# Reordered PE schedule for the score and FFN phases, V evacuation moved to another engine, and restacking DMAs divided over two issuing queues

A Trainium2 kernel in raw Bass, reviewed for correctness before it was run.

## The reference

~~~python
import numpy as np
import jax
import jax.numpy as jnp
def _softmax(x, axis=-1):
    return jax.nn.softmax(x, axis=axis)
def _gelu(x):
    return jax.nn.gelu(x, approximate=True)
def _silu(x):
    return jax.nn.silu(x)
def _sigmoid(x):
    return jax.nn.sigmoid(x)
def _layernorm(x, axis=-1, eps=1e-05):
    m = jnp.mean(x, axis=axis, keepdims=True)
    v = jnp.var(x, axis=axis, keepdims=True)
    return (x - m) / jnp.sqrt(v + eps)
def _scatter_add(tgt, idx, src, axis=0):
    return tgt.at[idx].add(src)
def _segment_sum(src, seg, n):
    return jax.ops.segment_sum(src, seg, n)
kernel_name = 'mk_recurrent_d1_jaxref_r8_d03f1b'
def setup_inputs(seed: int=0):
    np.random.seed(seed)
    _w = jnp.asarray
    def _L0_attn_setup():
        import jax, jax.numpy as jnp
        import numpy as np
        B, SQ, H = (2, 256, 256)
        NH = 16
        HN = H // NH
        key = jax.random.key(seed)
        ks = jax.random.split(key, 6)
        query = jax.random.normal(ks[0], (B, SQ, H), dtype=jnp.float32)
        k_in = jax.random.normal(ks[1], (B, SQ, H), dtype=jnp.float32)
        v_in = jax.random.normal(ks[2], (B, SQ, H), dtype=jnp.float32)
        Wqkv = jax.random.normal(ks[3], (3 * H, H), dtype=jnp.float32) * (1.0 / np.sqrt(H))
        Wproj = jax.random.normal(ks[4], (H, H), dtype=jnp.float32) * (1.0 / np.sqrt(H))
        bproj = jnp.zeros((H,), dtype=jnp.float32)
        return {'query': query, 'key': k_in, 'value': v_in, 'Wqkv': Wqkv, 'Wproj': Wproj, 'bproj': bproj}
    _L0_attn_in = _L0_attn_setup()
    def _L0_ffn_setup():
        import jax, jax.numpy as jnp
        import numpy as np
        L, N, E, H, K = (256, 8, 256, 1024, 8)
        key = jax.random.key(seed)
        ks = jax.random.split(key, 6)
        return {'x': jax.random.normal(ks[0], (L, N, E), dtype=jnp.float32), 'proj1': jax.random.normal(ks[1], (H, E), dtype=jnp.float32) * 0.02, 'proj1_bias': jax.random.normal(ks[2], (H,), dtype=jnp.float32) * 0.02, 'proj2': jax.random.normal(ks[3], (E, H), dtype=jnp.float32) * 0.02, 'proj2_bias': jax.random.normal(ks[4], (E,), dtype=jnp.float32) * 0.02, 'gate_w': jax.random.normal(ks[5], (E, K), dtype=jnp.float32)}
    _L0_ffn_in = _L0_ffn_setup()
    _d = {'L0_attn_query': _L0_attn_in['query'], 'L0_attn_key': _L0_attn_in['key'], 'L0_attn_value': _L0_attn_in['value'], 'L0_attn_Wqkv': _L0_attn_in['Wqkv'], 'L0_attn_Wproj': _L0_attn_in['Wproj'], 'L0_attn_bproj': _L0_attn_in['bproj'], 'L0_ffn_proj1': _L0_ffn_in['proj1'], 'L0_ffn_proj1_bias': _L0_ffn_in['proj1_bias'], 'L0_ffn_proj2': _L0_ffn_in['proj2'], 'L0_ffn_proj2_bias': _L0_ffn_in['proj2_bias'], 'L0_ffn_gate_w': _L0_ffn_in['gate_w']}
    _x0 = _d['L0_attn_query']
    _d['L0_attn_query'] = jax.random.normal(jax.random.fold_in(jax.random.key(seed), 1), (4, 256, 256), dtype=_x0.dtype)
    del _x0
    return _d
def reference(L0_attn_query, L0_attn_key, L0_attn_value, L0_attn_Wqkv, L0_attn_Wproj, L0_attn_bproj, L0_ffn_proj1, L0_ffn_proj1_bias, L0_ffn_proj2, L0_ffn_proj2_bias, L0_ffn_gate_w):
    def _L0_attn_ref(query, key, value, Wqkv, Wproj, bproj):
        import jax, jax.numpy as jnp
        import numpy as np
        B, SQ, H = (2, 256, 256)
        NH = 16
        HN = H // NH
        b, sq, h = query.shape
        nh, hn = (NH, HN)
        norm = 1.0 / jnp.sqrt(jnp.asarray(hn, query.dtype))
        x = jnp.transpose(query, (1, 0, 2)).reshape(sq * b, h)
        mixed = x @ Wqkv.T
        mixed = mixed.reshape(sq, b, nh, 3, hn)
        q = mixed[..., 0, :]
        k = mixed[..., 1, :]
        v = mixed[..., 2, :]
        q = q.reshape(sq, b * nh, hn).transpose(1, 0, 2)
        k = k.reshape(sq, b * nh, hn).transpose(1, 0, 2)
        v = v.reshape(sq, b * nh, hn).transpose(1, 0, 2)
        attn = jnp.einsum('gqd,gkd->gqk', q, k) * norm
        attn = jax.nn.softmax(attn, axis=-1)
        ctx = jnp.einsum('gqk,gkd->gqd', attn, v)
        ctx = ctx.reshape(nh, b, sq, hn)
        ctx = jnp.transpose(ctx, (2, 1, 0, 3)).reshape(sq * b, h)
        out = ctx @ Wproj.T + bproj
        out = out.reshape(sq, b, h)
        return jnp.transpose(out, (1, 0, 2))
    def _L0_ffn_ref(x, proj1, proj1_bias, proj2, proj2_bias, gate_w):
        import jax, jax.numpy as jnp
        import numpy as np
        L, N, E, H, K = (256, 8, 256, 1024, 8)
        dst = jnp.argmax(jnp.einsum('lne,ek->lnk', x, gate_w), axis=-1)
        h = jax.nn.gelu(jnp.einsum('lne,he->lnh', x, proj1) + proj1_bias, approximate=False)
        out = jnp.einsum('lnh,eh->lne', h, proj2) + proj2_bias
        del dst
        return out
    x = L0_attn_query
    xn = _layernorm(x, axis=-1)
    s = _L0_attn_ref(xn, L0_attn_key, L0_attn_value, L0_attn_Wqkv, L0_attn_Wproj, L0_attn_bproj)
    g = _silu(_L0_ffn_ref(xn, L0_ffn_proj1, L0_ffn_proj1_bias, L0_ffn_proj2, L0_ffn_proj2_bias, L0_ffn_gate_w))
    x = x + s * g
    return x
_drawn_inputs = setup_inputs
def setup_inputs(seed=0):
    import zlib
    import numpy as np
    out = dict(_drawn_inputs(seed))
    spreads = {'L0_attn_bproj': (0.0, 2.0)}
    factors = {'L0_attn_Wqkv': 6.253,
     'L0_attn_Wproj': 6.218,
     'L0_ffn_proj1': 5.661,
     'L0_ffn_proj1_bias': 8.0,
     'L0_ffn_proj2': 4.859,
     'L0_ffn_proj2_bias': 8.0}
    for name, (base, spread) in spreads.items():
        noise = np.random.default_rng([zlib.crc32(name.encode()), seed]).standard_normal(out[name].shape)
        drawn = base * np.exp(spread * noise) if base else spread * noise
        out[name] = jnp.asarray(drawn.astype(out[name].dtype))
    for name, factor in factors.items():
        out[name] = (out[name] * factor).astype(out[name].dtype)
    return out
~~~

## The kernel before

This version passed the check below.

~~~python
import concourse.bass as bass
from concourse import mybir
from contextlib import ExitStack
B, SQ, E = 4, 256, 256
NH, HN = 16, 16
F = 1024
P = 128
TOK = B * SQ
TT = TOK // P
HALF = TOK // 2
KC = E // P
FC = F // P
EPS = 1e-5
SCALE = HN ** -0.5
HP = NH // 2
GROUPS = B * 4
STK = 48
STM = STK + 2
WARM = 5
AHEAD = 6
VW = HN + 1
PAIRS = [(j, b) for half in range(2) for j in range(HP // 2) for b in (2 * half, 2 * half + 1)]
def build_order():
    order = [("XT", 0), ("XT", 1)] + [("QK", 0, i) for i in range(4)]
    order += [("XT", 2), ("XT", 3)] + [("QK", 1, i) for i in range(4)]
    order += [("V", 0, p) for p in range(2)]
    order += [("F1", n) for n in range(FC)]
    order += [("V", 1, p) for p in range(2)]
    ffn = [("F2", u, part) for u in range(TT) for part in range(4)]
    filler = [(s, 1) for s in ffn[:4 * TT // 2]] + [(("F1", n), 1.9) for n in range(FC, 2 * FC)]
    filler += [(s, 1) for s in ffn[4 * TT // 2:4 * TT // 2 + AHEAD]]
    ffn = ffn[4 * TT // 2 + AHEAD:]
    share = sum(w for _, w in filler) / len(PAIRS)
    at = 0
    for n in range(len(PAIRS)):
        while filler and at < (n + 1) * share - 0.5:
            step, w = filler.pop(0)
            order.append(step)
            at += w
        order += [("S", 2 * n), ("S", 2 * n + 1)]
        if n and PAIRS[n - 1][1] == B - 1:
            order.append(("MT", PAIRS[n - 1][0]))
    assert not filler
    for g in range(GROUPS):
        j, b = divmod(g, B)
        order += [("ST", 2 * g), ("ST", 2 * g + 1)]
        if g >= 1:
            order.append(("PV", g - 1))
        if ffn and (b <= 1 or len(ffn) > 2 * (HP // 2 - 1 - j)):
            order.append(ffn.pop(0))
        if g == 1:
            order.append(("MT", HP // 2 - 1))
        if b == 3:
            order.append(("TURN", 0, j))
        if b == 1 and j >= 1:
            order.append(("TURN", 1, j - 1))
        if b >= 2 and j >= 1:
            u = 2 * (j - 1) + b - 2
            order += [("PJ", u, 0), ("PJ", u, 1)]
        if g == GROUPS - 1:
            order.append(("GATE",))
    assert not ffn
    return order + [("PJ", 6, 0), ("PJ", 7, 0), ("PV", GROUPS - 1), ("TURN", 1, 3), ("PJ", 6, 1), ("PJ", 7, 1)]
def layer_kernel(nc, x, wqkv, w1, b1, w2, b2, wp, bp, out):
    f32, f32r = mybir.dt.float32, mybir.dt.float32r
    ALU, ACT, AX = mybir.AluOpType, mybir.ActivationFunctionType, mybir.AxisListType
    order = build_order()
    def steps(*kinds):
        return [s for s in order if s[0] in kinds]
    ctx = ExitStack()
    with ctx:
        def sem(name):
            return ctx.enter_context(nc.semaphore(name))
        slab = 53184
        arena = ctx.enter_context(nc.sbuf_tensor("arena", [P, slab], f32))
        base = nc.sbuf_base - slab * 4
        used = [0]
        def at(name, shape, dtype, where=None):
            size = 4
            for n in shape[1:]:
                size *= n
            if where is None:
                where = used[0]
                used[0] += (size + 31) // 32 * 32
                assert used[0] <= slab * 4, (name, used[0])
            return nc.alloc_sbuf_tensor_at(name, shape, dtype, offset=base + where)
        KB = 1024
        hT_at = used[0]
        hTh = at("hTh", [P, FC, HALF], f32r)
        hTl_at = used[0]
        hTl = at("hTl", [P, FC, HALF], f32r)
        hG = at("hG", [P, FC, HALF], f32, hTl_at)
        xs = at("xs", [P, TT, E], f32, hT_at)
        stage_at = used[0]
        stage = at("stage", [P, 2, 4, 2, HALF], f32r)
        PT = at("PT", [P, 4, 2, 2, SQ], f32, stage_at)
        ctxn = at("ctxn", [P, KC, SQ], f32, stage_at + 16 * KB)
        ctxT = at("ctxT", [P, KC, SQ], f32, stage_at + 18 * KB)
        wph = at("wph", [P, KC, E], f32r, stage_at + 20 * KB)
        wpl = at("wpl", [P, KC, E], f32r, stage_at + 22 * KB)
        cTh = at("cTh", [P, 2, KC, SQ], f32r, stage_at + 24 * KB)
        cTl = at("cTl", [P, 2, KC, SQ], f32r, stage_at + 28 * KB)
        qs = at("qs", [P, HP, TOK], f32r)
        ks = at("ks", [P, HP, TOK], f32r)
        xTh_at = used[0]
        xTh = at("xTh", [P, KC, TOK], f32r)
        xTl_at = used[0]
        xTl = at("xTl", [P, KC, TOK], f32r)
        xb = at("xb", [P, TT, E], f32, xTh_at)
        fin = at("fin", [P, 4, E], f32, xTl_at)
        bg = at("bg", [P, 2, E], f32, xTl_at + 4 * KB)
        w1h = at("w1h", [P, KC, F], f32r)
        w1l_at = used[0]
        w1l = at("w1l", [P, KC, F], f32r)
        w1_raw = at("w1_raw", [P, KC, F], f32, w1l_at)
        w2h = at("w2h", [P, FC, E], f32r)
        w2l_at = used[0]
        w2l = at("w2l", [P, FC, E], f32r)
        w2_raw = at("w2_raw", [P, FC, E], f32, w2l_at)
        wps = at("wps", [P, KC, E], f32)
        wq_at = used[0]
        wqh = at("wqh", [P, 3, KC, E], f32r)
        wql_at = used[0]
        wql = at("wql", [P, 3, KC, E], f32r)
        wqkv_raw = at("wqkv_raw", [P, 3, KC, E], f32, wql_at)
        gate = at("gate", [P, TT, E], f32, wq_at)
        yh = at("yh", [P, 2, E], f32, wq_at + 8 * KB)
        th = at("th", [P, 2, E], f32, wq_at + 10 * KB)
        VA = at("VA", [P, TT, NH, VW], f32)
        ident = at("ident", [P, P], f32)
        ones = at("ones", [2, SQ], f32)
        warm = at("warm", [P, HALF // 2], f32, stage_at)
        cd = at("cd", [P, 2, SQ], f32)
        b1s = at("b1s", [P, FC], f32)
        b2s = at("b2s", [P, E], f32)
        bps = at("bps", [P, E], f32)
        stats = at("stats", [P, TT, 6], f32)
        mv = at("mv", [P, TT, 2], f32)
        veps = at("veps", [P, TT], f32)
        mhalf = at("mhalf", [P, TT], f32)
        rstd = at("rstd", [P, TT], f32)
        negm = at("negm", [P, HP // 2, 2, 2, 2, B], f32)
        mm = at("mm", [2 * HP * 2, 2, 2, P], f32r)
        rc = at("rc", [P, 2, SQ // 32], f32)
        bank = ctx.enter_context(nc.psum_tensor("bank", [P, 8, HALF], f32))
        x_in = [sem(f"x_in{b}") for b in range(B)]
        wqkv_in = [sem(f"wqkv_in{c}") for c in range(3)]
        w1_in, w2_in, wp_in, bias_in = (sem(n) for n in ("w1_in", "w2_in", "wp_in", "bias_in"))
        x_again = sem("x_again")
        stored = [sem(f"stored{u}") for u in range(TT)]
        ident_set, ident_ready, ones_ready, va_ones, mhalf_set = (
            sem(n) for n in ("ident_set", "ident_ready", "ones_ready", "va_ones", "mhalf_set"))
        wqkv_hi, wqkv_lo, w1_hi, w1_lo, w2_hi, w2_lo = (
            sem(n) for n in ("wqkv_hi", "wqkv_lo", "w1_hi", "w1_lo", "w2_hi", "w2_lo"))
        stats_done, mv_done, veps_done, rstd_done, xn_done = (
            sem(n) for n in ("stats_done", "mv_done", "veps_done", "rstd_done", "xn_done"))
        xt_made, xt_hi, xt_lo = sem("xt_made"), sem("xt_hi"), sem("xt_lo")
        qk_made, qk_hi, qk_lo = sem("qk_made"), sem("qk_hi"), sem("qk_lo")
        v_made, v_out, f1_made, gelu_done = sem("v_made"), sem("v_out"), sem("f1_made"), sem("gelu_done")
        h_hi, h_lo, warm_set = sem("h_hi"), sem("h_lo"), sem("warm_set")
        stacked = [sem(f"stacked{h}") for h in range(2)]
        ones_rows = sem("ones_rows")
        s_made, max_done, st_made, exp_done = sem("s_made"), sem("max_done"), sem("st_made"), sem("exp_done")
        mt_made, m_hi, m_lo = sem("mt_made"), sem("m_hi"), sem("m_lo")
        m_rows = [sem(f"m_rows{j}") for j in range(HP // 2)]
        pv_made, cd_out, rc_done, norm_done = (sem(n) for n in ("pv_made", "cd_out", "rc_done", "norm_done"))
        turned, ct_hi, ct_lo, wp_hi, wp_lo = (sem(n) for n in ("turned", "ct_hi", "ct_lo", "wp_hi", "wp_lo"))
        f2_made, b2_half, yh_done, th_done, gate_done, bg_done, xb_done = (
            sem(n) for n in ("f2_made", "b2_half", "yh_done", "th_done", "gate_done", "bg_done", "xb_done"))
        pj_made, gated, fin_done = sem("pj_made"), sem("gated"), sem("fin_done")
        first_s = order.index(("S", 0))
        ring = ("QK", "V", "F1", "MT")
        def banks():
            home, free, taken, turn, count = {}, {}, {}, 0, {}
            for n, s in enumerate(order):
                kind = s[0]
                if kind in ("GATE", "TURN") or (kind == "F2" and s[2] > 0) or (kind == "PJ" and s[2] > 0):
                    continue
                count[kind] = count.get(kind, 0) + 1
                if kind == "XT":
                    home[s] = (2 * (s[1] % 2), 2 * (s[1] % 2) + 1)
                elif kind in ("S", "ST"):
                    slot = s[1] % (3 if kind == "S" else 2)
                    home[s] = (2 * slot, 2 * slot + 1)
                elif kind == "PV":
                    home[s] = (4 + s[1] % 2,)
                elif (kind in ring and s != ("MT", HP // 2 - 1)) or (kind == "F2" and s[1] < TT // 2):
                    home[s] = (5 + turn % 3,) if n < first_s else (6 + turn % 2,)
                    turn += 1
                elif kind == "F2" or s[:2] == ("PJ", TT - 1):
                    home[s] = (6,)
                else:
                    home[s] = (7,)
                free[s] = list(dict.fromkeys(taken[k] for k in home[s] if k in taken))
                done = {"XT": xt_lo, "QK": qk_lo, "V": v_out, "F1": gelu_done, "F2": yh_done, "MT": m_lo, "S": max_done,
                        "ST": exp_done, "PV": cd_out, "PJ": gated}[kind]
                for k in home[s]:
                    taken[k] = (done, count[kind] * (KC if kind == "XT" else 1))
            return home, free
        home, free = banks()
        def bank_of(*s):
            return bank[:, home[s][0], :]
        def scores_of(*s):
            return bank[:, home[s][0]:home[s][0] + 2, :].rearrange("p a (q c) -> p a q c", q=2)
        block = ctx.enter_context(nc.Block())
        @block.sync
        def _(sp):
            x_t = x.rearrange("(b p t) e -> p b (t e)", p=P, t=2)
            out_t = out.rearrange("(b p t) e -> p b t e", p=P, t=2)
            for b in range(2):
                sp.dma_start(xs[:, 2 * b:2 * b + 2, :], x_t[:, b, :]).then_inc(x_in[b], 16)
            for c in range(3):
                sp.dma_start(wqkv_raw[:, c], wqkv[c]).then_inc(wqkv_in[c], 16)
            for b in range(2, B):
                sp.dma_start(xs[:, 2 * b:2 * b + 2, :], x_t[:, b, :]).then_inc(x_in[b], 16)
            sp.dma_start(w1_raw[:], w1).then_inc(w1_in, 16)
            sp.dma_start(w2_raw[:], w2).then_inc(w2_in, 16)
            for m in range(4):
                for odd in range(2):
                    row, src = 32 * m + HN * odd, 4 * HN * odd + HN * m
                    sp.dma_start(wps[row:row + HN], wp[src:src + HN]).then_inc(wp_in, 16)
            sp.wait_ge(ones_ready, 1)
            for par in range(2):
                sp.dma_start(ks[64 * par + STK:64 * par + STM, :, :].bitcast(f32)
                             .rearrange("p h (b t) -> p (h b) t", t=SQ),
                             ones[0:2, None, :].to_broadcast([2, HP * B, SQ])).then_inc(ones_rows, 16)
            for h in range(2):
                cols = slice(h * HALF, (h + 1) * HALF)
                for i in range(4):
                    stack, parts = (qs, (0, 0, 1)) if i < 2 else (ks, (0, 1, 0))
                    sp.wait_ge(qk_hi, 4 * h + i + 1)
                    sp.wait_ge(qk_lo, 4 * h + i + 1)
                    for n, part in enumerate(parts):
                        row = 64 * (i % 2) + n
                        sp.dma_start(stack[row:row + STK:3, :, cols].bitcast(f32),
                                     stage[:, h, i, part, :].bitcast(f32)).then_inc(stacked[h], 16)
            for j in range(HP // 2):
                if j == 2:
                    sp.wait_ge(f1_made, 2 * FC)
                    sp.dma_start(xb[:].rearrange("p (b t) e -> p b (t e)", t=2), x_t).then_inc(x_again, 16)
                sp.wait_ge(m_hi, j + 1)
                sp.wait_ge(m_lo, j + 1)
                for qt in range(2):
                    for part in range(2):
                        rows = qs[STK + part:P:64, 2 * j:2 * j + 2, :].rearrange("a h (b q t) -> a (h b) q t", q=2, t=P)
                        sp.dma_start(rows[:, :, qt, :].bitcast(f32),
                                     mm[qt * NH:(qt + 1) * NH, j % 2, part, :].bitcast(f32)).then_inc(m_rows[j], 16)
            for u in range(TT):
                sp.wait_ge(fin_done, u + 1)
                sp.dma_start(out_t[:, u // 2, u % 2, :],
                             fin[:, u % 4, :]).then_inc(stored[u], 16)
            for u in range(TT):
                sp.wait_ge(stored[u], 16)
        @block.gpsimd
        def _(pool):
            nc.gpsimd.memset(mhalf[:], -0.5).then_inc(mhalf_set, 1)
            nc.gpsimd.memset(ident[:], 0.0).then_inc(ident_set, 1)
            pool.wait_ge(ident_set, 1)
            nc.gpsimd.affine_select(out=ident[:], in_=ident[:], compare_op=ALU.not_equal, fill=1.0, base=0,
                                    pattern=[[-1, P]], channel_multiplier=1).then_inc(ident_ready, 1)
            nc.gpsimd.memset(ones[:], 1.0).then_inc(ones_ready, 1)
            nc.gpsimd.memset(VA[:, :, :, HN:VW], 1.0).then_inc(va_ones, 1)
            def rsqrt(b):
                pool.wait_ge(veps_done, b + 1)
                nc.gpsimd.tensor_tensor(rstd[:, 2 * b:2 * b + 2], veps[:, 2 * b:2 * b + 2],
                                        mhalf[:, 2 * b:2 * b + 2], ALU.pow).then_inc(rstd_done, 1)
            pool.wait_ge(mhalf_set, 1)
            rsqrt(0)
            rsqrt(1)
            for c in range(3):
                pool.wait_ge(wqkv_hi, c + 1)
                nc.gpsimd.tensor_tensor(wql[:, c], wqkv_raw[:, c], wqh[:, c].bitcast(f32),
                                        ALU.subtract).then_inc(wqkv_lo, 1)
            rsqrt(2)
            rsqrt(3)
            for kc in range(KC):
                pool.wait_ge(w1_hi, kc + 1)
                nc.gpsimd.tensor_tensor(w1l[:, kc, :], w1_raw[:, kc, :], w1h[:, kc, :].bitcast(f32),
                                        ALU.subtract).then_inc(w1_lo, 1)
            for q in range(2):
                pool.wait_ge(w2_hi, q + 1)
                fs = slice(4 * q, 4 * q + 4)
                nc.gpsimd.tensor_tensor(w2l[:, fs, :], w2_raw[:, fs, :], w2h[:, fs, :].bitcast(f32),
                                        ALU.subtract).then_inc(w2_lo, 1)
            for n in range(2 * FC):
                pool.wait_ge(h_hi, n + 1)
                nc.gpsimd.tensor_tensor(hTl[:, n % FC, :], hG[:, n % FC, :], hTh[:, n % FC, :].bitcast(f32),
                                        ALU.subtract).then_inc(h_lo, 1)
            pool.wait_ge(wp_hi, 1)
            nc.gpsimd.tensor_tensor(wpl[:], wps[:], wph[:].bitcast(f32), ALU.subtract).then_inc(wp_lo, 1)
            pool.wait_ge(x_again, 16)
            pool.wait_ge(bias_in, 48)
            for u in range(TT):
                pool.wait_ge(gate_done, u + 1)
                if u >= 2:
                    pool.wait_ge(xb_done, u - 1)
                nc.gpsimd.tensor_tensor(bg[:, u % 2, :], gate[:, u, :], bps[:], ALU.mult).then_inc(bg_done, 1)
                pool.wait_ge(bg_done, u + 1)
                nc.gpsimd.tensor_tensor(xb[:, u, :], xb[:, u, :], bg[:, u % 2, :], ALU.add).then_inc(xb_done, 1)
        @block.scalar
        def _(act):
            act.dma_start(b1s[:], b1).then_inc(bias_in, 16)
            act.dma_start(b2s[:], b2.to_broadcast([P, E])).then_inc(bias_in, 16)
            act.dma_start(bps[:], bp.to_broadcast([P, E])).then_inc(bias_in, 16)
            act.wait_ge(warm_set, 1)
            nc.scalar.activation(rc[0:1, 0, 0:1], warm[0:1, 0:1], ACT.Gelu)
            def split_wqkv(c):
                act.wait_ge(wqkv_in[c], 16)
                nc.scalar.activation(wqh[:, c], wqkv_raw[:, c], ACT.Copy).then_inc(wqkv_hi, 1)
            split_wqkv(0)
            split_wqkv(1)
            n_qk = n_v = n_f1 = n_mt = 0
            for s in order:
                if s[0] == "XT":
                    b = s[1]
                    act.wait_ge(xt_made, b + 1)
                    for kc in range(KC):
                        nc.scalar.activation(xTh[:, kc, b * SQ:(b + 1) * SQ], bank[:, home[("XT", b)][kc], 0:SQ],
                                             ACT.Copy).then_inc(xt_hi, 1)
                    if b == 0:
                        split_wqkv(2)
                elif s[0] == "QK":
                    h, i = s[1:]
                    act.wait_ge(qk_made, n_qk + 1)
                    nc.scalar.activation(stage[:, h, i, 0, :], bank_of(*s), ACT.Copy,
                                         scale=SCALE if i < 2 else 1.0).then_inc(qk_hi, 1)
                    n_qk += 1
                    if n_qk in (5, 6):
                        act.wait_ge(w1_in, 16)
                        kc = n_qk - 5
                        nc.scalar.activation(w1h[:, kc, :], w1_raw[:, kc, :], ACT.Copy).then_inc(w1_hi, 1)
                    if n_qk == 8:
                        act.wait_ge(w2_in, 16)
                        for q in range(2):
                            fs = slice(4 * q, 4 * q + 4)
                            nc.scalar.activation(w2h[:, fs, :], w2_raw[:, fs, :], ACT.Copy).then_inc(w2_hi, 1)
                elif s[0] == "V":
                    h, p = s[1:]
                    act.wait_ge(v_made, n_v + 1)
                    tt = 4 * h + 2 * p
                    nc.scalar.activation(VA[:, tt:tt + 2, :, 0:HN],
                                         bank_of(*s).rearrange("p (t n d) -> p t n d", t=2, d=HN),
                                         ACT.Copy).then_inc(v_out, 1)
                    n_v += 1
                elif s[0] == "F1":
                    f = s[1] % FC
                    if n_f1 == 0:
                        act.wait_ge(bias_in, 48)
                        act.wait_ge(xt_made, B)
                    if n_f1 == FC:
                        act.wait_ge(f2_made, TT // 2)
                    act.wait_ge(f1_made, n_f1 + 1)
                    nc.scalar.activation(hG[:, f, :], bank_of(*s), ACT.Gelu,
                                         bias=b1s[:, f:f + 1]).then_inc(gelu_done, 1)
                    n_f1 += 1
                    act.wait_ge(gelu_done, n_f1)
                    nc.scalar.activation(hTh[:, f, :], hG[:, f, :], ACT.Copy).then_inc(h_hi, 1)
                elif s[0] == "MT":
                    if s[1] >= 2:
                        act.wait_ge(m_rows[s[1] - 2], 64)
                    act.wait_ge(mt_made, n_mt + 1)
                    nc.scalar.activation(mm[:, s[1] % 2, 0, :], bank_of(*s)[0:2 * HP * 2, 0:P], ACT.Copy).then_inc(m_hi, 1)
                    n_mt += 1
                elif s[0] == "ST":
                    w = s[1]
                    act.wait_ge(st_made, w + 1)
                    if w < 4:
                        act.wait_ge(stacked[0], 192)
                    if w >= 4:
                        act.wait_ge(pv_made, (w - 4) // 2 + 1)
                    nc.scalar.activation(PT[:, w % 4], scores_of(*s), ACT.Exp).then_inc(exp_done, 1)
                    if w == 4:
                        act.wait_ge(wp_in, 128)
                        act.wait_ge(stacked[1], 192)
                        nc.scalar.activation(wph[:], wps[:], ACT.Copy).then_inc(wp_hi, 1)
                elif s[0] == "F2" and s[2] == 3:
                    u = s[1]
                    act.wait_ge(yh_done, u + 1)
                    if u >= 2:
                        act.wait_ge(gate_done, u - 1)
                    nc.scalar.activation(th[:, u % 2, :], yh[:, u % 2, :], ACT.Tanh).then_inc(th_done, 1)
                elif s[0] == "TURN":
                    kc, j = s[1:]
                    act.wait_ge(turned, KC * j + kc + 1)
                    if j >= 2:
                        act.wait_ge(pj_made, 2 * (j - 1))
                    nc.scalar.activation(cTh[:, j % 2, kc, :], ctxT[:, kc, :], ACT.Copy).then_inc(ct_hi, 1)
        @block.vector
        def _(dve):
            def norm_stats(b):
                dve.wait_ge(x_in[b], 16)
                for t in (2 * b, 2 * b + 1):
                    nc.vector.bn_stats(stats[:, t, :], xs[:, t, :]).then_inc(stats_done, 1)
                for t in (2 * b, 2 * b + 1):
                    dve.wait_ge(stats_done, t + 1)
                    nc.vector.bn_aggr(mv[:, t, :], stats[:, t, :]).then_inc(mv_done, 1)
                dve.wait_ge(mv_done, 2 * b + 2)
                nc.vector.tensor_scalar_add(veps[:, 2 * b:2 * b + 2], mv[:, 2 * b:2 * b + 2, 1],
                                            EPS).then_inc(veps_done, 1)
            def norm_apply(b):
                dve.wait_ge(rstd_done, b + 1)
                for t in (2 * b, 2 * b + 1):
                    nc.vector.tensor_scalar(xs[:, t, :], xs[:, t, :], mv[:, t, 0:1], rstd[:, t:t + 1],
                                            ALU.subtract, ALU.mult).then_inc(xn_done, 1)
            def finish_gate(u):
                dve.wait_ge(yh_done, u + 1)
                dve.wait_ge(th_done, u + 1)
                nc.vector.scalar_tensor_tensor(gate[:, u, :], th[:, u % 2, :], 1.0, yh[:, u % 2, :],
                                               ALU.add, ALU.mult).then_inc(gate_done, 1)
            nc.vector.memset(warm[:], 0.0).then_inc(warm_set, 1)
            norm_stats(0)
            norm_stats(1)
            norm_apply(0)
            norm_apply(1)
            n_qk = n_mt = 0
            for s in order:
                if s[0] == "XT":
                    b = s[1]
                    cols = slice(b * SQ, (b + 1) * SQ)
                    for kc in range(KC):
                        dve.wait_ge(xt_hi, KC * b + kc + 1)
                        nc.vector.tensor_tensor(xTl[:, kc, cols], bank[:, home[("XT", b)][kc], 0:SQ],
                                                xTh[:, kc, cols].bitcast(f32), ALU.subtract).then_inc(xt_lo, 1)
                    if b == 1:
                        norm_stats(2)
                        norm_stats(3)
                elif s[0] == "QK":
                    h, i = s[1:]
                    dve.wait_ge(qk_hi, n_qk + 1)
                    nc.vector.scalar_tensor_tensor(stage[:, h, i, 1, :], bank_of(*s),
                                                   SCALE if i < 2 else 1.0, stage[:, h, i, 0, :].bitcast(f32),
                                                   ALU.mult, ALU.subtract).then_inc(qk_lo, 1)
                    n_qk += 1
                    if n_qk <= 2:
                        norm_apply(n_qk + 1)
                elif s[0] == "S":
                    j, b = PAIRS[s[1] // 2]
                    dve.wait_ge(s_made, s[1] + 1)
                    nc.vector.tensor_reduce(negm[:, j, :, :, s[1] % 2, b].rearrange("p q a -> p a q"), scores_of(*s),
                                            axis=AX.X, op=ALU.max, negate=True).then_inc(max_done, 1)
                elif s[0] == "MT":
                    dve.wait_ge(m_hi, n_mt + 1)
                    nc.vector.tensor_tensor(mm[:, s[1] % 2, 1, :], bank_of(*s)[0:2 * HP * 2, 0:P],
                                            mm[:, s[1] % 2, 0, :].bitcast(f32), ALU.subtract).then_inc(m_lo, 1)
                    n_mt += 1
                elif s[0] == "PV":
                    g = s[1]
                    j, b = divmod(g, B)
                    kc, odd = divmod(b, 2)
                    dve.wait_ge(pv_made, g + 1)
                    if g == 0:
                        dve.wait_ge(stacked[1], 192)
                    if g >= 2:
                        dve.wait_ge(norm_done, g - 1)
                    nc.vector.transpose(cd[:, g % 2, :], bank_of(*s)[:, 0:SQ]).then_inc(cd_out, 1)
                    tv = cd[:, g % 2, :].rearrange("p (c r) -> p c r", r=32)
                    dve.wait_ge(cd_out, g + 1)
                    nc.vector.reciprocal(rc[:, g % 2], tv[:, :, HN]).then_inc(rc_done, 1)
                    dve.wait_ge(rc_done, g + 1)
                    if j >= 1:
                        dve.wait_ge(turned, KC * (j - 1) + kc + 1)
                    nc.vector.tensor_tensor(
                        ctxn[:, kc, :].rearrange("p (c r) -> p c r", r=32)[:, :, HN * odd:HN * (odd + 1)],
                        tv[:, :, 0:HN], rc[:, g % 2, :, None].to_broadcast([P, SQ // 32, HN]),
                        ALU.mult).then_inc(norm_done, 1)
                    if odd:
                        dve.wait_ge(norm_done, g + 1)
                        if j >= 1:
                            dve.wait_ge(ct_lo, KC * (j - 1) + kc + 1)
                        nc.vector.transpose(ctxT[:, kc, :], ctxn[:, kc, :]).then_inc(turned, 1)
                elif s[0] == "F2" and s[2] == 3:
                    u = s[1]
                    if u == 0:
                        dve.wait_ge(bias_in, 48)
                        nc.vector.tensor_scalar(b2s[:], b2s[:], 0.5, None, ALU.mult).then_inc(b2_half, 1)
                        dve.wait_ge(b2_half, 1)
                        dve.wait_ge(v_made, 4)
                    dve.wait_ge(f2_made, u + 1)
                    if u >= 2:
                        dve.wait_ge(gate_done, u - 1)
                    nc.vector.scalar_tensor_tensor(yh[:, u % 2, :], bank_of("F2", u, 0)[:, 0:E], 0.5, b2s[:],
                                                   ALU.mult, ALU.add).then_inc(yh_done, 1)
                    if u >= 1:
                        finish_gate(u - 1)
                elif s[0] == "GATE":
                    finish_gate(TT - 1)
                elif s[0] == "TURN":
                    kc, j = s[1:]
                    dve.wait_ge(ct_hi, KC * j + kc + 1)
                    nc.vector.tensor_tensor(cTl[:, j % 2, kc, :], ctxT[:, kc, :],
                                            cTh[:, j % 2, kc, :].bitcast(f32), ALU.subtract).then_inc(ct_lo, 1)
                elif s[0] == "PJ" and s[2] == KC - 1:
                    u = s[1]
                    dve.wait_ge(pj_made, u + 1)
                    dve.wait_ge(xb_done, u + 1)
                    if u >= 4:
                        dve.wait_ge(stored[u - 4], 16)
                    dst = fin[:, u % 4, :]
                    nc.vector.tensor_tensor(dst, bank_of("PJ", u, 0)[:, 0:E], gate[:, u, :], ALU.mult).then_inc(gated, 1)
                    dve.wait_ge(gated, u + 1)
                    nc.vector.tensor_tensor(dst, dst, xb[:, u, :], ALU.add).then_inc(fin_done, 1)
        @block.tensor
        def _(pe):
            def product(dst, lhs, rhs, chunks, first=True, last=True, rhs_hi=None, lhs_lo=None, rhs_lo=None,
                        passes=((0, 0), (1, 0), (0, 1))):
                todo = [(kc, a, b) for a, b in passes for kc in chunks]
                for n, (kc, a, b) in enumerate(todo):
                    if rhs_hi and (a, b) == (0, 0):
                        pe.wait_ge(rhs_hi[0], rhs_hi[1] + n + 1)
                    if rhs_lo and (a, b) == (0, 1):
                        pe.wait_ge(rhs_lo[0], rhs_lo[1] + n - 2 * len(chunks) + 1)
                    if lhs_lo and (a, b, kc) == (1, 0, chunks[0]):
                        pe.wait_ge(*lhs_lo)
                    m = nc.tensor.matmul(dst, lhs(kc, a), rhs(kc, b), start=first and n == 0,
                                         stop=last and n == len(todo) - 1)
                return m
            def wait_free(s):
                for done, value in free[s]:
                    pe.wait_ge(done, value)
            def warm_up():
                for _ in range(WARM):
                    nc.tensor.matmul(bank[:, 7, 0:HALF // 2], warm[:, 0:P], warm[:], start=True, stop=True)
            pe.wait_ge(warm_set, 1)
            warm_up()
            pe.wait_ge(ident_ready, 1)
            for s in order:
                if s[0] == "XT":
                    b = s[1]
                    wait_free(s)
                    for t in range(2):
                        pe.wait_ge(xn_done, 2 * b + t + 1)
                        for kc in range(KC):
                            last = nc.tensor.transpose(bank[:, home[("XT", b)][kc], 0:SQ][:, t * P:(t + 1) * P],
                                                       xs[:, 2 * b + t, kc * P:(kc + 1) * P], ident[:])
                    last.then_inc(xt_made, 1)
                elif s[0] == "QK":
                    h, i = s[1:]
                    pe.wait_ge(wqkv_hi, i // 2 + 1)
                    wait_free(s)
                    cuts = [(0, SQ), (1, SQ)] if (h, i) == (0, 0) else [(h, HALF)]
                    for n, width in cuts:
                        cols = slice(n * width, (n + 1) * width)
                        seen = KC * (cols.stop // SQ - 1)
                        last = product(bank_of(*s)[:, n * width % HALF:n * width % HALF + width],
                                       lambda kc, a: (wqh, wql)[a][:, i // 2, kc, (i % 2) * P:(i % 2 + 1) * P],
                                       lambda kc, a: (xTh, xTl)[a][:, kc, cols], range(KC),
                                       rhs_hi=(xt_hi, seen), lhs_lo=(wqkv_lo, i // 2 + 1), rhs_lo=(xt_lo, seen))
                    last.then_inc(qk_made, 1)
                elif s[0] == "V":
                    h, p = s[1:]
                    pe.wait_ge(wqkv_lo, 3)
                    wait_free(s)
                    for t in range(2):
                        c = (4 * h + 2 * p + t) * P
                        last = product(bank_of(*s)[:, t * E:(t + 1) * E],
                                       lambda kc, a: (xTh, xTl)[a][:, kc, c:c + P],
                                       lambda kc, a: (wqh, wql)[a][:, 2, kc, :], range(KC))
                    last.then_inc(v_made, 1)
                elif s[0] == "F1":
                    h, f = divmod(s[1], FC)
                    pe.wait_ge(w1_hi, 2)
                    wait_free(s)
                    product(bank_of(*s),
                            lambda kc, a: (w1h, w1l)[a][:, kc, f * P:(f + 1) * P],
                            lambda kc, a: (xTh, xTl)[a][:, kc, h * HALF:(h + 1) * HALF], range(KC),
                            lhs_lo=(w1_lo, 2)).then_inc(f1_made, 1)
                elif s[0] == "S":
                    j, b = PAIRS[s[1] // 2]
                    hp = 2 * j + s[1] % 2
                    if s[1] in (0, B * HP // 2):
                        pe.wait_ge(stacked[b // 2], 192)
                    wait_free(s)
                    for qt in range(2):
                        for par in range(2):
                            rows = slice(64 * par, 64 * par + STK)
                            c = b * SQ + qt * P
                            last = nc.tensor.matmul(scores_of(*s)[:, par, qt, :], qs[rows, hp, c:c + P],
                                                    ks[rows, hp, b * SQ:(b + 1) * SQ], start=True, stop=True)
                    last.then_inc(s_made, 1)
                elif s[0] == "MT":
                    j = s[1]
                    pe.wait_ge(max_done, 2 * (PAIRS.index((j, B - 1)) + 1))
                    wait_free(s)
                    nc.tensor.transpose(bank_of(*s)[0:2 * HP * 2, 0:P], negm[:, j].rearrange("p q a h b -> p (q a h b)"),
                                        ident[:]).then_inc(mt_made, 1)
                elif s[0] == "ST":
                    j, b = divmod(s[1] // 2, B)
                    hp = 2 * j + s[1] % 2
                    if b == 0 and s[1] % 2 == 0:
                        pe.wait_ge(m_rows[j], 64)
                        pe.wait_ge(ones_rows, 32)
                    wait_free(s)
                    for kt in range(2):
                        for par in range(2):
                            rows = slice(64 * par, 64 * par + STM)
                            c = b * SQ + kt * P
                            last = nc.tensor.matmul(scores_of(*s)[:, par, kt, :], ks[rows, hp, c:c + P],
                                                    qs[rows, hp, b * SQ:(b + 1) * SQ], start=True, stop=True)
                    last.then_inc(st_made, 1)
                elif s[0] == "F2":
                    u, part = s[1:]
                    fs = range(2 * part, 2 * part + 2)
                    c = (u % 4) * P
                    pe.wait_ge(h_lo, FC * (u // 4) + fs[-1] + 1)
                    if part == 0:
                        pe.wait_ge(w2_lo, 2)
                        wait_free(s)
                    m = product(bank_of("F2", u, 0)[:, 0:E],
                                lambda fc, a: (hTh, hTl)[a][:, fc, c:c + P],
                                lambda fc, a: (w2h, w2l)[a][:, fc, :], fs, first=part == 0, last=part == 3)
                    if part == 3:
                        m.then_inc(f2_made, 1)
                elif s[0] == "PV":
                    g = s[1]
                    j, b = divmod(g, B)
                    pe.wait_ge(exp_done, 2 * g + 2)
                    if g == 0:
                        pe.wait_ge(v_out, 4)
                        pe.wait_ge(va_ones, 1)
                        pe.wait_ge(gelu_done, 2 * FC)
                    wait_free(s)
                    for kt in range(2):
                        for m in range(4):
                            w = 2 * g + m // 2
                            last = nc.tensor.matmul(bank_of(*s)[32 * m:32 * m + VW, 0:SQ], VA[:, 2 * b + kt, 4 * j + m, :],
                                                    PT[:, w % 4, m % 2, kt, :], start=(kt == 0), stop=(kt == 1))
                    last.then_inc(pv_made, 1)
                elif s[0] == "PJ":
                    u, kc = s[1:]
                    j, qt = divmod(u, 2)
                    pe.wait_ge(ct_hi, KC * j + kc + 1)
                    if u == 0:
                        pe.wait_ge(wp_lo, 1)
                    if kc == 0:
                        wait_free(s)
                    last = product(bank_of("PJ", u, 0)[:, 0:E],
                                   lambda k, a: (cTh, cTl)[a][:, j % 2, k, qt * P:(qt + 1) * P],
                                   lambda k, a: (wph, wpl)[a][:, k, :], range(kc, kc + 1),
                                   first=kc == 0, last=kc == KC - 1, lhs_lo=(ct_lo, KC * j + kc + 1),
                                   passes=((0, 0), (0, 1), (1, 0)))
                    if kc == KC - 1:
                        last.then_inc(pj_made, 1)
def kernel(**inputs):
    import numpy as np
    import concourse.bacc as bacc
    from concourse.bass_utils import run_bass_kernel_spmd
    a = {n: np.asarray(v) for n, v in inputs.items()}
    x = a["L0_attn_query"].reshape(TOK, E)
    w = a["L0_attn_Wqkv"].reshape(2, 2, 4, 3, HN, E)
    qk = w[:, :, :, 0:2].transpose(3, 1, 4, 2, 0, 5).reshape(2 * E, E)
    v = w[:, :, :, 2].transpose(2, 0, 1, 3, 4).reshape(E, E)
    def chunks(wt):
        return np.ascontiguousarray(wt.reshape(-1, P, wt.shape[1]).transpose(1, 0, 2))
    arrays = {
        "x": x,
        "wqkv": np.stack([chunks(c.T) for c in (qk[:E], qk[E:], v)]),
        "w1": chunks(a["L0_ffn_proj1"].T),
        "b1": np.ascontiguousarray(a["L0_ffn_proj1_bias"].reshape(FC, P).T),
        "w2": chunks(a["L0_ffn_proj2"].T),
        "b2": a["L0_ffn_proj2_bias"].reshape(1, E),
        "wp": chunks(a["L0_attn_Wproj"].T),
        "bp": a["L0_attn_bproj"].reshape(1, E),
    }
    nc = bacc.Bacc("TRN2", target_bir_lowering=False, num_devices=1)
    f32 = mybir.dt.float32
    args = [nc.dram_tensor(n, v.shape, f32, kind="ExternalInput").ap() for n, v in arrays.items()]
    out = nc.dram_tensor("out", (TOK, E), f32, kind="ExternalOutput").ap()
    layer_kernel(nc, *args, out)
    r = run_bass_kernel_spmd(nc, [arrays], core_ids=[0])
    return r.results[0]["out"].reshape(B, SQ, E)
~~~

## The change

The change reaches the first score product sooner and keeps the engines fed during the score phase. All V products now come right after QK, only two F1 steps run before the first S, and the remaining F1 steps and part of the F2 steps fill gaps between bursts of three S steps, which matches the three PSUM score slots. VectorE copies V out of PSUM so that ScalarE is freer. The copies that restack Q and K are issued half from the sync queue and half from the scalar queue, so that neither sequencer issues them all.

~~~diff
--- before.py
+++ after.py
@@ -17,31 +17,32 @@
 STK = 48
 STM = STK + 2
 WARM = 5
 AHEAD = 6
+BURST = 3
+LEAD = 2
 VW = HN + 1
 PAIRS = [(j, b) for half in range(2) for j in range(HP // 2) for b in (2 * half, 2 * half + 1)]
 def build_order():
     order = [("XT", 0), ("XT", 1)] + [("QK", 0, i) for i in range(4)]
     order += [("XT", 2), ("XT", 3)] + [("QK", 1, i) for i in range(4)]
-    order += [("V", 0, p) for p in range(2)]
-    order += [("F1", n) for n in range(FC)]
-    order += [("V", 1, p) for p in range(2)]
+    order += [("V", h, p) for h in range(2) for p in range(2)]
+    order += [("F1", n) for n in range(LEAD)]
     ffn = [("F2", u, part) for u in range(TT) for part in range(4)]
-    filler = [(s, 1) for s in ffn[:4 * TT // 2]] + [(("F1", n), 1.9) for n in range(FC, 2 * FC)]
-    filler += [(s, 1) for s in ffn[4 * TT // 2:4 * TT // 2 + AHEAD]]
-    ffn = ffn[4 * TT // 2 + AHEAD:]
-    share = sum(w for _, w in filler) / len(PAIRS)
-    at = 0
-    for n in range(len(PAIRS)):
+    filler = [(("F1", n), 1.9) for n in range(LEAD, FC)] + [(s, 1) for s in ffn[:2 * TT]]
+    filler += [(("F1", n), 1.9) for n in range(FC, 2 * FC)] + [(s, 1) for s in ffn[2 * TT:2 * TT + AHEAD]]
+    ffn = ffn[2 * TT + AHEAD:]
+    bursts = [range(n, min(n + BURST, 2 * len(PAIRS))) for n in range(0, 2 * len(PAIRS), BURST)]
+    share = sum(w for _, w in filler) / len(bursts)
+    at, turn = 0, []
+    for n, burst in enumerate(bursts):
+        order += [("MT", j) for j in turn] + [("S", u) for u in burst]
+        turn = [PAIRS[u // 2][0] for u in burst if u % 2 and PAIRS[u // 2][1] == B - 1]
         while filler and at < (n + 1) * share - 0.5:
             step, w = filler.pop(0)
             order.append(step)
             at += w
-        order += [("S", 2 * n), ("S", 2 * n + 1)]
-        if n and PAIRS[n - 1][1] == B - 1:
-            order.append(("MT", PAIRS[n - 1][0]))
-    assert not filler
+    assert turn == [HP // 2 - 1] and not filler
     for g in range(GROUPS):
         j, b = divmod(g, B)
         order += [("ST", 2 * g), ("ST", 2 * g + 1)]
         if g >= 1:
@@ -167,9 +168,9 @@
         turned, ct_hi, ct_lo, wp_hi, wp_lo = (sem(n) for n in ("turned", "ct_hi", "ct_lo", "wp_hi", "wp_lo"))
         f2_made, b2_half, yh_done, th_done, gate_done, bg_done, xb_done = (
             sem(n) for n in ("f2_made", "b2_half", "yh_done", "th_done", "gate_done", "bg_done", "xb_done"))
         pj_made, gated, fin_done = sem("pj_made"), sem("gated"), sem("fin_done")
-        first_s = order.index(("S", 0))
+        first_s, late = order.index(("S", 0)), order.index(("F2", TT // 2, 0))
         ring = ("QK", "V", "F1", "MT")
         def banks():
             home, free, taken, turn, count = {}, {}, {}, 0, {}
             for n, s in enumerate(order):
@@ -183,9 +184,9 @@
                     slot = s[1] % (3 if kind == "S" else 2)
                     home[s] = (2 * slot, 2 * slot + 1)
                 elif kind == "PV":
                     home[s] = (4 + s[1] % 2,)
-                elif (kind in ring and s != ("MT", HP // 2 - 1)) or (kind == "F2" and s[1] < TT // 2):
+                elif (kind in ring and not (kind == "MT" and n > late)) or (kind == "F2" and s[1] < TT // 2):
                     home[s] = (5 + turn % 3,) if n < first_s else (6 + turn % 2,)
                     turn += 1
                 elif kind == "F2" or s[:2] == ("PJ", TT - 1):
                     home[s] = (6,)
@@ -201,8 +202,17 @@
         def bank_of(*s):
             return bank[:, home[s][0], :]
         def scores_of(*s):
             return bank[:, home[s][0]:home[s][0] + 2, :].rearrange("p a (q c) -> p a q c", q=2)
+        def restack(queue, h, i):
+            cols = slice(h * HALF, (h + 1) * HALF)
+            stack, parts = (qs, (0, 0, 1)) if i < 2 else (ks, (0, 1, 0))
+            queue.wait_ge(qk_hi, 4 * h + i + 1)
+            queue.wait_ge(qk_lo, 4 * h + i + 1)
+            for n, part in enumerate(parts):
+                row = 64 * (i % 2) + n
+                queue.dma_start(stack[row:row + STK:3, :, cols].bitcast(f32),
+                                stage[:, h, i, part, :].bitcast(f32)).then_inc(stacked[h], 16)
         block = ctx.enter_context(nc.Block())
         @block.sync
         def _(sp):
             x_t = x.rearrange("(b p t) e -> p b (t e)", p=P, t=2)
@@ -224,17 +234,10 @@
                 sp.dma_start(ks[64 * par + STK:64 * par + STM, :, :].bitcast(f32)
                              .rearrange("p h (b t) -> p (h b) t", t=SQ),
                              ones[0:2, None, :].to_broadcast([2, HP * B, SQ])).then_inc(ones_rows, 16)
             for h in range(2):
-                cols = slice(h * HALF, (h + 1) * HALF)
-                for i in range(4):
-                    stack, parts = (qs, (0, 0, 1)) if i < 2 else (ks, (0, 1, 0))
-                    sp.wait_ge(qk_hi, 4 * h + i + 1)
-                    sp.wait_ge(qk_lo, 4 * h + i + 1)
-                    for n, part in enumerate(parts):
-                        row = 64 * (i % 2) + n
-                        sp.dma_start(stack[row:row + STK:3, :, cols].bitcast(f32),
-                                     stage[:, h, i, part, :].bitcast(f32)).then_inc(stacked[h], 16)
+                for i in (0, 2):
+                    restack(sp, h, i)
             for j in range(HP // 2):
                 if j == 2:
                     sp.wait_ge(f1_made, 2 * FC)
                     sp.dma_start(xb[:].rearrange("p (b t) e -> p b (t e)", t=2), x_t).then_inc(x_again, 16)
@@ -308,9 +311,9 @@
                 act.wait_ge(wqkv_in[c], 16)
                 nc.scalar.activation(wqh[:, c], wqkv_raw[:, c], ACT.Copy).then_inc(wqkv_hi, 1)
             split_wqkv(0)
             split_wqkv(1)
-            n_qk = n_v = n_f1 = n_mt = 0
+            n_qk = n_f1 = n_mt = 0
             for s in order:
                 if s[0] == "XT":
                     b = s[1]
                     act.wait_ge(xt_made, b + 1)
@@ -318,14 +321,18 @@
                         nc.scalar.activation(xTh[:, kc, b * SQ:(b + 1) * SQ], bank[:, home[("XT", b)][kc], 0:SQ],
                                              ACT.Copy).then_inc(xt_hi, 1)
                     if b == 0:
                         split_wqkv(2)
+                    if b == 2:
+                        restack(act, 0, 3)
                 elif s[0] == "QK":
                     h, i = s[1:]
                     act.wait_ge(qk_made, n_qk + 1)
                     nc.scalar.activation(stage[:, h, i, 0, :], bank_of(*s), ACT.Copy,
                                          scale=SCALE if i < 2 else 1.0).then_inc(qk_hi, 1)
                     n_qk += 1
+                    if i == 2:
+                        restack(act, h, 1)
                     if n_qk in (5, 6):
                         act.wait_ge(w1_in, 16)
                         kc = n_qk - 5
                         nc.scalar.activation(w1h[:, kc, :], w1_raw[:, kc, :], ACT.Copy).then_inc(w1_hi, 1)
@@ -333,19 +340,12 @@
                         act.wait_ge(w2_in, 16)
                         for q in range(2):
                             fs = slice(4 * q, 4 * q + 4)
                             nc.scalar.activation(w2h[:, fs, :], w2_raw[:, fs, :], ACT.Copy).then_inc(w2_hi, 1)
-                elif s[0] == "V":
-                    h, p = s[1:]
-                    act.wait_ge(v_made, n_v + 1)
-                    tt = 4 * h + 2 * p
-                    nc.scalar.activation(VA[:, tt:tt + 2, :, 0:HN],
-                                         bank_of(*s).rearrange("p (t n d) -> p t n d", t=2, d=HN),
-                                         ACT.Copy).then_inc(v_out, 1)
-                    n_v += 1
                 elif s[0] == "F1":
                     f = s[1] % FC
                     if n_f1 == 0:
+                        restack(act, 1, 3)
                         act.wait_ge(bias_in, 48)
                         act.wait_ge(xt_made, B)
                     if n_f1 == FC:
                         act.wait_ge(f2_made, TT // 2)
@@ -411,9 +411,9 @@
             norm_stats(0)
             norm_stats(1)
             norm_apply(0)
             norm_apply(1)
-            n_qk = n_mt = 0
+            n_qk = n_mt = n_v = 0
             for s in order:
                 if s[0] == "XT":
                     b = s[1]
                     cols = slice(b * SQ, (b + 1) * SQ)
@@ -432,8 +432,15 @@
                                                    ALU.mult, ALU.subtract).then_inc(qk_lo, 1)
                     n_qk += 1
                     if n_qk <= 2:
                         norm_apply(n_qk + 1)
+                elif s[0] == "V":
+                    h, p = s[1:]
+                    n_v += 1
+                    dve.wait_ge(v_made, n_v)
+                    tt = 4 * h + 2 * p
+                    nc.vector.tensor_copy(VA[:, tt:tt + 2, :, 0:HN],
+                                          bank_of(*s).rearrange("p (t n d) -> p t n d", t=2, d=HN)).then_inc(v_out, 1)
                 elif s[0] == "S":
                     j, b = PAIRS[s[1] // 2]
                     dve.wait_ge(s_made, s[1] + 1)
                     nc.vector.tensor_reduce(negm[:, j, :, :, s[1] % 2, b].rearrange("p q a -> p a q"), scores_of(*s),
~~~

## The check

The check is the build for the chip, then a run in the instruction-level simulator with its race detector on. The run must end, and the outputs must be finite and agree with the reference within bounds. The ways it can end:

A. it passes
B. a data race: two accesses to the same memory (SBUF, PSUM or DRAM) that nothing orders, a PSUM bank conflict among them
C. a semaphore race: a wait that different increments can meet, or an increment or clear that is not ordered with a wait and can change what the wait sees
D. deadlock or hang: instructions wait on each other for ever, whether the build finds the cycle, the simulator stops, or the run times out
E. NaN or inf turns up in an output or on the way
F. wrong values: finite, but they differ from the reference by more than the check allows
G. a read of memory that was never written or still holds another tile's data, or an access out of bounds
H. the build refuses the kernel: no space, an operand or instruction that the hardware rules do not allow, or a check of the builder such as low-precision accumulation
I. the chip stops the program with an error

## The review, before the run

**Schedule (worked out).** There are 11 bursts and the filler weighs 11.4 + 16 + 15.2 + 6 = 48.6, so `share` is about 4.418.
- F1 2–4 follow burst 0, F1 5–6 follow burst 1, and F1 7 with F2(0,0–1) follow burst 2.
- F2(3,3), F1 8 and F1 9 follow burst 6. F1 15, F2(4,0) and F2(4,1) follow burst 9. F2(4,2) to F2(5,1) follow burst 10.
- At the last step `at` is 47.6 < 48.1, so the filler empties.
- The b = 3 odd scores are u = 19, 23, 27 and 31. MT 0, 1 and 2 therefore precede bursts 7, 8 and 10, and `turn == [3]` holds at the end.
- MT waits for `max_done` 20, 24 and 28. By then S 20, S 23 and S 29 have been issued, so each wait is reachable.

**PSUM banks.** The riskiest spot is an MT landing in a bank with an open F2 accumulation.
- MT 2 falls between F2(4,1) and F2(4,2), and F2 4 is open in bank 6. On the ring it would take turn 34, which is bank 6. The new test `kind == "MT" and n > late` sends it to bank 7, behind F1 15's `gelu_done` 16.
- MT 3 then waits for `m_lo` 3, and the first PJ waits for `m_lo` 4.
- F2 groups 0–3 take turns 20–23 with no other ring step between their parts. MT 0 (bank 6) and MT 1 (bank 7) fall between F1 steps.
- S 0 and S 1 wait for `xt_lo` 6 and 8. S 2 takes banks 4 and 5 and waits for F1 0's `gelu_done` 1. F1 3 in bank 7 waits for `v_out` 4.
- ST 0, ST 1 and PV 0 wait for `max_done` 31, 32 and 30.

**V on VectorE.** `v_out` now comes only from VectorE, after `dve.wait_ge(v_made, n_v)`, and reaches 4. PV 0 and the bank reuse wait on it. Both access patterns are [128, 2, 16, 16] in f32, with one PSUM input. The ones column of `VA` is disjoint and ordered by `va_ones`. The overlay of `gate`/`yh`/`th` on `wqh`/`wql` still sits behind `dve.wait_ge(v_made, 4)`.

**Restacking.** This place deserves the least trust, because two queues now increment one semaphore.
- For each h, i = 0 and 2 go from sync and i = 1 and 3 from scalar. That is 4 × 3 × 16 = 192 increments.
- Every wait on `stacked` asks for 192, so no subset of the DMAs can satisfy it. The Trainium skill's page on DMA warns about sharing a semaphore when a wait is for less than the total; no such wait exists here.
- Each copy follows waits on both `qk_hi` and `qk_lo`, including ScalarE's wait on its own `qk_hi`.
- Destination rows are disjoint: the three interleaved sets fill 0–47 and 64–111. The ones and max rows are 48–49 and 112–113.
- `stage` is reused by `PT` after `stacked[0]`, and by `ctxn` and `wph` after `stacked[1]`. These waits are unchanged.

**Deadlock.** ScalarE's new waits look backwards in the order.
- `restack(act, 0, 3)` at XT 2 needs VectorE's QK(0,3).
- `restack(act, h, 1)` at QK(h,2) needs QK(h,1).
- `restack(act, 1, 3)` at F1 0 needs QK(1,3).
- VectorE's `norm_apply(2)` and `norm_apply(3)`, on that path, need GpSimd's `rsqrt`. That follows `wqkv_hi` 3, which ScalarE issues at XT 0. The chain closes without a cycle.
- F1 0 precedes S 0 in the order, so the last scalar copies are issued before ScalarE needs anything behind the scores.
- Sync's `f1_made` 16 wait at j = 2 comes after MT 0 and MT 1 are served. ScalarE's MT 2 needs only `m_rows[0]`.

**FFN buffers.** The second F1 half still waits for `f2_made` 4, and F2(3,3) precedes F1 8. `hTh` over `xs` is guarded by `xt_made` 4. `xb` over `xTh` is guarded by `f1_made` 16, which in PE order implies QK and V have finished reading.

**Numerics and build.** The products, splits and softmax shift are the same. The V copy stays fp32. Allocation is unchanged, and the scalar queue already issued plain DMAs. The removed ScalarE `n_v` has no remaining use there.

Chances: A 88%, B 4%, C 3%, D 2%, E 0.5%, F 1%, G 0.5%, H 0.5%, I 0.5%.

Forecast: A.

## The result

The version passed the check.

## An earlier try

An earlier version of this change deadlocked:

~~~text
DeadlockException: Deadlock detected!
simulate(): machine quiescent with 45 timeline(s) still parked — deadlock:
  core 0 I-155: parked on SemWait { wait: SyncWait { sync_type: semaphore, id: 157, ant_name: Some("m_hi"), wait_mode: sem_ge_imm, wait_value: Some(3), wait_reg: None }, receive_overhead_ns: 0 }
  core 0 I-1644: parked on DeviceAcquire { device: Engine { engine: PE, component: WAIT_STAGE }, role: OTHER, parts: DeviceParts { mask: 65535, mode: 0 } }
  core 0 I-1644: parked on SemWait { wait: SyncWait { sync_type: semaphore, id: 174, ant_name: Some("yh_done"), wait_mode: sem_ge_imm, wait_value: Some(5), wait_reg: None }, receive_overhead_ns: 29 }
  core 0 I-1646: parked on DeviceAcquire { device: Engine { engine: PE, component: WAIT_STAGE }, role: OTHER, parts: DeviceParts { mask: 65535, mode: 0 } }
  core 0 I-1647: parked on DeviceAcquire { device: Engine { engine: PE, component: WAIT_STAGE }, role: OTHER, parts: DeviceParts { mask: 65535, mode: 0 } }
  core 0 I-1648: parked on DeviceAcquire { device: Engine { engine: PE, component: WAIT_STAGE }, role: OTHER, parts: DeviceParts { mask: 65535, mode: 0 } }
[cut]
~~~

From that version to this one:

~~~diff
--- before.py
+++ after.py
@@ -169,7 +169,7 @@
         f2_made, b2_half, yh_done, th_done, gate_done, bg_done, xb_done = (
             sem(n) for n in ("f2_made", "b2_half", "yh_done", "th_done", "gate_done", "bg_done", "xb_done"))
         pj_made, gated, fin_done = sem("pj_made"), sem("gated"), sem("fin_done")
-        first_s = order.index(("S", 0))
+        first_s, late = order.index(("S", 0)), order.index(("F2", TT // 2, 0))
         ring = ("QK", "V", "F1", "MT")
         def banks():
             home, free, taken, turn, count = {}, {}, {}, 0, {}
@@ -185,7 +185,7 @@
                     home[s] = (2 * slot, 2 * slot + 1)
                 elif kind == "PV":
                     home[s] = (4 + s[1] % 2,)
-                elif (kind in ring and s != ("MT", HP // 2 - 1)) or (kind == "F2" and s[1] < TT // 2):
+                elif (kind in ring and not (kind == "MT" and n > late)) or (kind == "F2" and s[1] < TT // 2):
                     home[s] = (5 + turn % 3,) if n < first_s else (6 + turn % 2,)
                     turn += 1
                 elif kind == "F2" or s[:2] == ("PJ", TT - 1):
~~~

## Which parts matter

Each of these was run through the same check:

- the change without its part at lines 348 to 436 (from `act.wait_ge(bias_in, 48)`) of the kernel before: deadlocked ("DeadlockException: Deadlock detected! / simulate(): machine quiescent with 65 timeline(s) still parked — deadlock: /   core 0 I-1179: parked on DeviceAcquire { device: Engine { engine: PE, component: WAIT_STAGE }, role: OTHER, parts: DeviceParts { mask: 65535, mode: 0 } }")

## Why

**The score transpose inside an open F2 group.** This place decides the change, and the earlier try shows it. With the new bursts the PE order runs F1 15, F2(4,0), F2(4,1), MT 2, S 30, S 31, F2(4,2), F2(4,3).

Counted through `banks()`, eight QK, four V, F1 0–7, F2 0–3, F1 8–15, MT 0 and MT 1 take turns 0 to 33. The old rule kept only `("MT", HP // 2 - 1)` off the ring. MT 2 therefore took turn 34 and `6 + turn % 2` gave bank 6.

F2(4,0) had already claimed bank 6 and recorded `yh_done` 5 as its release. `wait_free` for MT 2 thus waited for `yh_done` 5. VectorE raises that only after `f2_made` 5, which comes from F2(4,3), later on the same PE queue. The waiter stands before its own supplier, so it never ends.

The log agrees. One instruction is parked on `yh_done` with `wait_value: Some(5)`, and others are parked on the PE wait stage. Another is parked on `m_hi` 3, a value that sync at j = 2 and VectorE at MT 2 both wait for. By the code, MT 2 is the only PE step in that version that waits for `yh_done` 5.

The two versions differ only in `late` and in `not (kind == "MT" and n > late)`. MT 2 now falls through to bank 7 and waits for F1 15's `gelu_done` 16, which earlier work supplies. MT 3 follows in bank 7 behind `m_lo` 3.

In the kernel before, the filler ahead of pair 14 had already issued F2(4,3), and MT 2 came after that pair. The old rule was enough there, so the reordering made it unsafe.

**V evacuation and the last scalar restack.** The run without the part at lines 348 to 436 lost `restack(act, 1, 3)`, the `n_v` start value and VectorE's V branch. ScalarE's V branch stayed removed, so nothing raised `v_out`.

V(0,0) has turn 8 and V(1,1) has turn 11, both in bank 7, so V(1,1) waits for `v_out` 1 on the PE. `stacked[1]` would also stop at 144 of 192. That run deadlocked. It does not show which loss alone is fatal, but in PE order V(1,1) comes before S 16, the first PE wait on `stacked[1]`.

In the full change `dve.wait_ge(v_made, n_v)` orders the copy after the product, and `.then_inc(v_out, 1)` orders bank reuse and PV after the copy.

**Two queues on one `stacked` semaphore.** Each half receives 4 × 3 × 16 = 192 increments, two of the four i values from each queue. Every wait asks for 192, so the order of completion does not matter. A wait below the total could pass with another queue's copies; that was not run.

`restack` waits for both `qk_hi` and `qk_lo` before reading `stage`. ScalarE's three call sites wait for its own earlier `qk_hi` increments and for VectorE work that earlier steps feed.

**F1 against F2.** The second F1 half overwrites `hG` and `hTh` after `act.wait_ge(f2_made, TT // 2)`. The filler puts F2(3,3) ahead of F1 8, so that wait can be met.

**Not settled.** Other values of `BURST`, `LEAD` or `AHEAD` were not run, nor was the restack split alone. Whether the new order is faster is not shown.

## On a chip

The pass does not show the time gained. The Trainium skill's page on DMA says that copies issued from different engines run on the same 16 DMA engines and that only issue time is saved, so dividing the restacks may gain little. That the 192 waits hold in any completion order rests on the code; a run on a chip is not shown.

## The review in hindsight

The forecast was right, and the deciding step was the placement of MT 2: "On the ring it would take turn 34, which is bank 6", followed by the new test that sends it to bank 7. The earlier try deadlocked at that place, with the `yh_done` 5 wait that the bank arithmetic implies. The review noted that F2 4 was open in bank 6 but did not spell out the cycle: MT 2 waits for `yh_done` 5, which F2(4,3) must first make possible.

The ranking is uneven. An MT in a bank with an open F2 accumulation is called the "riskiest spot", yet the restacking is named as the place that "deserves the least trust". The earlier try put a fragile point at MT 2. The restacking argument, 192 increments against waits of 192 only, is sound by the code, but no run isolates it.

## What to carry to other kernels

When steps on an in-order engine are reordered, recompute which PSUM bank each step gets and what must release it, and check that the release does not depend on a later step of the same queue. Where banks are released whole, as in this kernel, a PSUM-writing step placed between the parts of an open accumulation needs a bank that the accumulation does not hold; here a rule that exempted only one MT deadlocked once the bursts moved another. When an evacuation moves to another engine, check that its completion semaphore still has a producer: the run without the new V branch and the last scalar restack deadlocked.
